# A change to a kernel

A Trainium2 kernel in Tile. Each change is traced through the code before it is run; then its result is given, and at the end why.

## The inputs

From the reference program:

~~~python
kernel_name = 'mk_gnn_ffn_d2_gnn_r16_6a7632'
~~~

The reference program's inputs, by name, type and shape:

~~~text
x: float32 [3125, 256]
src: int32 [50000]
dst: int32 [50000]
L0_gnn_W: float32 [256, 512]
L0_gnn_b: float32 [256]
L0_ffn_Wg: float32 [8, 256]
L0_ffn_bg: float32 [8]
L0_ffn_W1: float32 [8, 1024, 256]
L0_ffn_b1: float32 [8, 1024]
L0_ffn_W2: float32 [8, 256, 1024]
L0_ffn_b2: float32 [8, 256]
L1_gnn_W1: float32 [256, 256]
L1_gnn_W2: float32 [256, 256]
L1_gnn_b: float32 [256]
L1_ffn_router_w: float32 [8, 256]
L1_ffn_w1: float32 [8, 256, 256]
L1_ffn_b1: float32 [8, 256]
L1_ffn_w2: float32 [8, 256, 256]
L1_ffn_b2: float32 [8, 256]
~~~

## The kernel

This version passes the check below. Parts that the changes do not touch are left out, as marked.

~~~python
from contextlib import ExitStack
import concourse.bass as bass
import concourse.tile as tile
from concourse import mybir
from concourse.masks import make_identity
from concourse._compat import with_exitstack
F32 = mybir.dt.float32
F16 = mybir.dt.float16
BF16 = mybir.dt.bfloat16
I32 = mybir.dt.int32
AF = mybir.ActivationFunctionType
OP = mybir.AluOpType
AX = mybir.AxisListType
P = 128
D = 256
N = 3125
T = (N + P - 1) // P
LAST = N - (T - 1) * P
E = 50000
# ... lines 20 to 26 stand in the diff
GC = 20
NK = (E + T * (P - 1)) // P
KC = 416
NE = 8
H = 1024
HC = H // P
KD = D // P
EPS = 1e-5
assert NK <= KC
HALVES = ((0, 14), (14, T))
UNITS = (4, 3)
FIXED = [NE * u for u in UNITS]
SX = 2
XS = 10
def tokens(h):
    t0, t1 = HALVES[h]
    return min(t1 * P, N) - t0 * P
def extra(h):
    each = tokens(h) - UNITS[h] * P
    return max(min(-(-each // (SX * P)) * m, (2 * tokens(h) - m * (UNITS[h] * P - SX * P + 1)) // (SX * P))
               for m in range(1, NE + 1))
assert max(extra(h) for h in range(2)) <= XS
W = 4
GT = P // W
GW = (T * GT + P - 1) // P
SG = GT // 2
B = 32
NB = (E - P) // B + 2
BL = (E + B - 1) // B
def groups(n, size, first=0):
    return [(a, min(a + size, n)) for a in range(first, n, size)]
def run(steps):
    while True:
        try:
            next(steps)
        except StopIteration as end:
            return end.value
def pairs(ap, n):
    return ap[:, :, None, :].to_broadcast([P, ap.shape[1], n // 2, 2])
def in_pairs(ap):
    return ap.rearrange("p m (n i) -> p m n i", i=2)
def broadcast_rows(ap, n):
    return bass.AP(tensor=ap.tensor, offset=ap.offset, ap=[[0, P], [1, n]])
@with_exitstack
def gnn_ffn_kernel(ctx: ExitStack, tc: tile.TileContext, x, src_a, src_d, dst_d, dst_row,
                   gW, gb, fWg, fbg, fW1, fb1, fW2, fb2,
                   hW1, hW2, hb, rW, mw1, mb1, mw2, mb2, out):
    nc = tc.nc
    PSUM = bass.MemoryType.PSUM
    const = ctx.enter_context(tc.tile_pool(name="const", bufs=1))
    keep = ctx.enter_context(tc.tile_pool(name="keep", bufs=1))
    small = ctx.enter_context(tc.tile_pool(name="small", bufs=2))
    psum = ctx.enter_context(tc.tile_pool(name="psum", bufs=2, space=PSUM))
    dram = ctx.enter_context(tc.tile_pool(name="dram", bufs=1, space=bass.MemoryType.DRAM))
    def bank(shape, dtype, tag, bufs=2):
        return psum.tile(shape, dtype, tag=tag, name=tag, bufs=bufs)
    ENGINES = {mybir.EngineType.PE, mybir.EngineType.DVE, mybir.EngineType.Activation,
               mybir.EngineType.Pool, mybir.EngineType.SP}
    in_order = ExitStack()
    in_order.enter_context(tc.manual_schedule(engines=ENGINES))
    X = keep.tile([P, T, D], F32)
    si_all = keep.tile([P, CD], I32)
    nc.sync.dma_start(out=si_all, in_=src_d)
    for a, b in groups(T - 1, 6):
        nc.sync.dma_start(out=X[:, a:b, :], in_=x[a * P:b * P, :].rearrange("(t p) d -> p t d", p=P))
    di_all = keep.tile([P, CD], I32)
    nc.sync.dma_start(out=di_all, in_=dst_d)
    iota_i = const.tile([P, KC], I32)
    nc.gpsimd.iota(iota_i, pattern=[[1, KC]], base=0, channel_multiplier=0)
    ident = const.tile([P, P], F32)
# ... lines 97 to 104 stand in the diff
    nc.gpsimd.iota(rowi, pattern=[[1, 2]], base=0, channel_multiplier=2)
    upwardi = const.tile([P, NE], I32)
    nc.gpsimd.iota(upwardi, pattern=[[-1, NE]], base=NE, channel_multiplier=0)
    before_f = const.tile([P, NE, NE], F32)
    nc.gpsimd.memset(before_f, 1.0)
    nc.gpsimd.affine_select(out=before_f, in_=before_f, compare_op=OP.is_gt, fill=0.0, base=0,
                            pattern=[[1, NE], [-1, NE]], channel_multiplier=0)
    upper = const.tile([P, P], F32)
    nc.gpsimd.memset(upper, 1.0)
    nc.gpsimd.affine_select(out=upper, in_=upper, compare_op=OP.is_gt, fill=0.0, base=0,
                            pattern=[[1, P]], channel_multiplier=-1)
    eps = const.tile([P, 1], F32)
    nc.vector.memset(eps, EPS)
    zero_b = const.tile([P, 2 * D], BF16)
    nc.vector.memset(zero_b, 0.0)
    zeros = zero_b.bitcast(F32)
    nc.vector.memset(X[:, T - 1, :], 0.0)
    nc.sync.dma_start(out=X[:LAST, T - 1, :], in_=x[(T - 1) * P:, :])
    nf = (BL + P - 1) // P
    fi = keep.tile([P, nf], I32)
    nc.vector.memset(fi, 1 << 20)
    iota_f = const.tile([P, KC], F32)
    iota_h = const.tile([P, KC], F16)
    iota_b = const.tile([P, P], BF16)
    before = const.tile([P, NE, NE], BF16)
    upper_b = const.tile([P, P], BF16)
    tile1 = const.tile([P, T, 2], BF16)
    ones_f = const.tile([P, P], F32)
    ones_b = const.tile([P, 1], BF16)
    all_b = const.tile([P, P], BF16)
    row2 = const.tile([P, 2], F32)
    upward = const.tile([P, NE], F32)
    real = const.tile([P, 1], F32)
    node = const.tile([P, T], F32)
    def constants():
        nc.vector.tensor_copy(iota_f, iota_i)
        nc.vector.tensor_copy(iota_h, iota_i)
        nc.vector.tensor_copy(iota_b, iota_i[:, :P])
        nc.vector.tensor_copy(before, before_f)
        nc.vector.tensor_copy(upper_b, upper)
        nc.vector.tensor_copy(tile1, iota_i[:, 1:T + 1, None].to_broadcast([P, T, 2]))
        nc.vector.memset(ones_f, 1.0)
        nc.vector.memset(ones_b, 1.0)
        nc.vector.memset(all_b, 1.0)
        nc.vector.tensor_copy(row2, rowi)
        nc.vector.tensor_copy(upward, upwardi)
        nc.vector.tensor_scalar(real, row2[:, 0:1], float(2 * LAST), None, OP.is_lt)
        nc.vector.tensor_copy(node, nodei)
    of_first = ExitStack()
    fconst = of_first.enter_context(tc.tile_pool(name="fconst", bufs=1, side="right", reuse_waits="tile"))
    gWo = fconst.tile([P, KD, D + 2 * NE], F32)
    nc.scalar.dma_start(out=gWo[:, :, :D], in_=gW[:D, :].rearrange("(k p) o -> p k o", p=P))
    gWn = fconst.tile([P, KD, D + NE], F32)
    nc.scalar.dma_start(out=gWn[:, :, :D], in_=gW[D:, :].rearrange("(k p) o -> p k o", p=P))
    gbc = fconst.tile([P, KD], F32)
    nc.scalar.dma_start(out=gbc, in_=bass.AP(tensor=gb.tensor, offset=gb.offset, ap=[[1, P], [P, KD]]))
    gbt = fconst.tile([P, D], F32)
    nc.scalar.dma_start(out=gbt, in_=broadcast_rows(gb, D))
    fWgt = const.tile([P, KD, NE], F32)
    nc.scalar.dma_start(out=fWgt, in_=fWg.rearrange("(k p) e -> p k e", p=P))
    fbgt = const.tile([P, NE], F32)
    nc.scalar.dma_start(out=fbgt, in_=broadcast_rows(fbg, NE))
    nc.scalar.dma_start(out=fi[:, :nf - 1], in_=bass.AP(tensor=dst_row.tensor, offset=dst_row.offset,
                                                        ap=[[B, P], [B * P, nf - 1]]))
    nc.scalar.dma_start(out=fi[:BL - (nf - 1) * P, nf - 1:],
                        in_=bass.AP(tensor=dst_row.tensor, offset=dst_row.offset + (nf - 1) * B * P,
                                    ap=[[B, BL - (nf - 1) * P], [1, 1]]))
    hW1t = const.tile([P, KD, D], F32)
    nc.scalar.dma_start(out=hW1t, in_=hW1.rearrange("(k p) o -> p k o", p=P))
    hW2t = const.tile([P, KD, D], F32)
    nc.scalar.dma_start(out=hW2t, in_=hW2.rearrange("(k p) o -> p k o", p=P))
    hbt = const.tile([P, D], F32)
    nc.scalar.dma_start(out=hbt, in_=broadcast_rows(hb, D))
    rWt = const.tile([P, KD, NE], F32)
    nc.scalar.dma_start(out=rWt, in_=rW.rearrange("(k p) e -> p k e", p=P))
    wtab = dram.tile([NB, 2, P], I32, name="wtab")
    deg = keep.tile([P, T], F32)
    has = keep.tile([P, T], F32)
    nbr = keep.tile([P, T], I32)
    chunk = keep.tile([P, T], I32)
# ... lines 185 to 199 left out
    ztab = dram.tile([T * P, D + NE], F32, name="ztab")
    mvx = fconst.tile([P, T, 2], F32)
    dev = fconst.tile([P, T], F32)
    gates = fconst.tile([P, 2, NE], F32)
    extra = fconst.tile([P, T, 2 * NE], F32)
    pre = fconst.tile([P, T, NE], F32)
    minus = fconst.tile([P, T], F32)
    hT = fconst.tile([P, T, KD, P], F32)
    def stat(src, mv, t):
        st = small.tile([P, 6], F32, tag="st", name="st", bufs=4)
        nc.vector.bn_stats(st, src)
        nc.vector.bn_aggr(mv[:, t, :], st)
    def root(mv, t0, t1):
        nc.scalar.activation(dev[:, t0:t1] if mv is mvx else mv[:, t0:t1, 1], mv[:, t0:t1, 1], AF.Sqrt, bias=eps)
    def scales(mv, t0, t1):
        nc.vector.reciprocal(mv[:, t0:t1, 1], dev[:, t0:t1] if mv is mvx else mv[:, t0:t1, 1])
        nc.vector.scalar_tensor_tensor(minus[:, t0:t1], mv[:, t0:t1, 0], -1.0, mv[:, t0:t1, 1], OP.mult, OP.mult)
    def normed_by_act(dst, src, mv, t):
        nc.scalar.activation(dst, src, AF.Identity, bias=minus[:, t:t + 1], scale=mv[:, t, 1:2])
    def gate_products(pool):
        WT = pool.tile([P, 2, KD, KD, P], F32, name="WT", bufs=1)
        for w, W in enumerate((gWo, gWn)):
            pt = bank([P, KD, KD, P], F32, "tr")
            for k in range(KD):
                for o in range(KD):
                    nc.tensor.transpose(pt[:, k, o, :], W[:, k, o * P:(o + 1) * P], ident)
            nc.scalar.copy(WT[:, w], pt)
        nc.scalar.copy(gWo[:, :, D + NE:], fWgt)
        yield
        yield
        for w, W in enumerate((gWo, gWn)):
            pg = bank([P, KD, NE], F32, "y")
            for k in range(KD):
                for o in range(KD):
                    nc.tensor.matmul(pg[:, k, :], WT[:, w, k, o, :], fWgt[:, o, :], start=(o == 0),
                                     stop=(o == KD - 1))
            nc.scalar.copy(W[:, :, D:D + NE], pg)
            yield
        ps = bank([P, 2, NE], F32, "y")
        for k in range(KD):
            nc.tensor.matmul(ps[:, 0, :], ones_f, fWgt[:, k, :], start=(k == 0), stop=(k == KD - 1))
        for k in range(KD):
            nc.tensor.matmul(ps[:, 1, :], gbc[:, k:k + 1].to_broadcast([P, P]), fWgt[:, k, :], start=(k == 0),
                             stop=(k == KD - 1))
        nc.scalar.copy(gates, ps)
    turning, ready = {}, {}
    def turn_x(t):
        if t < T:
            pt = bank([P, KD, P], F32, "tr")
            for k in range(KD):
                nc.tensor.transpose(pt[:, k, :], ready[t][:, k * P:(k + 1) * P], ident)
            nc.scalar.copy(hT[:, t], pt)
    def times_w(pool, t):
        if 0 <= t < T:
            po = bank([P, D + NE], F32, "y")
            for k in range(KD):
                nc.tensor.matmul(po, hT[:, t, k, :], gWn[:, k, :], start=(k == 0), stop=(k == KD - 1))
            if t % 2 == 0:
                turning["z"] = pool.tile([P, 2, D + NE], F32, name="zs", bufs=4)
            nc.scalar.copy(turning["z"][:, t % 2, :], po)
            if t % 2 or t == T - 1:
                a = t - t % 2
                nc.sync.dma_start(out=ztab[a * P:(t + 1) * P, :].rearrange("(t p) d -> p t d", p=P),
                                  in_=turning["z"][:, :t + 1 - a, :])
    of_norm = ExitStack()
    xp = of_norm.enter_context(tc.tile_pool(name="front", bufs=1, side="right", reuse_waits="tile"))
    def norm_x(t):
        if t < T:
            ready[t] = xp.tile([P, D], F32, name="xn", bufs=15)
            normed_by_act(ready[t], X[:, t, :], mvx, t)
    def plus_bias(engine, t):
        engine.tensor_add(X[:, t, :], X[:, t, :], gbt)
    with tc.tile_pool(name="edges", bufs=2, reuse_waits="tile") as ep:
        WR = NB // 120
        assert WR * 120 == NB
        wrows = ep.tile([120, WR, 2, P], I32, bufs=1)
        for i, a in enumerate((src_a, dst_row)):
            def edges(first, dims):
                return bass.AP(tensor=a.tensor, offset=a.offset + first, ap=dims + [[1, P]])
            nc.sync.dma_start(out=wrows[:119, :, i, :], in_=edges(0, [[WR * B, 119], [B, WR]]))
# ... lines 280 to 313 stand in the diff
        parts_e = groups(CD, P)
        def edge_rows(a, b):
            pe = bank([P, 2, P], F32, "y")
            nc.tensor.transpose(pe[:b - a, 0, :], sf[:, a:b], ident)
            nc.tensor.transpose(pe[:b - a, 1, :], df[:, a:b], ident)
# ... lines 319 to 345 stand in the diff
                nc.vector.tensor_copy(sf, si_all)
                nc.vector.tensor_scalar(df, di_all, lanef, None, OP.add)
            hot, tiles = hots.pop(g)
# ... lines 349 to 359 stand in the diff
            if g >= lag:
                turn_x(g - lag)
                times_w(xp, g - lag - 1)
            if g % 2 == 0 and g:
                for t in (g - 2, g - 1):
                    norm_x(t)
                    plus_bias(nc.gpsimd, t)
            if g == NG - 2:
                nc.sync.dma_start(out=wtab.rearrange("(p r) i l -> p r i l", p=120), in_=wrows)
            if g > 1 and clears and next(clears[0], 0) == 0:
                clears.pop(0)
        scales(mvx, NG - 1, NG)
        scales(mvx, half, T)
        expo = ep.tile([P, NG, T], I32, bufs=1)
        nc.vector.tensor_scalar(expo, sums[:, :, 1, :].bitcast(I32), 23, None, OP.logical_shift_right)
        gbase = ep.tile([P, NG], F32, bufs=1)
        nc.vector.tensor_scalar(gbase, iota_f[:, :NG], 256.0, None, OP.mult)
        key = ep.tile([P, NG, T], F32, bufs=1)
        nc.vector.scalar_tensor_tensor(key, expo, 0.5, gbase[:, :, None].to_broadcast([P, NG, T]),
                                       OP.is_gt, OP.mult)
        nc.vector.tensor_add(key, key, expo)
        last = ep.tile([P, T], F32, bufs=1)
        nc.vector.tensor_reduce(last, key.rearrange("p g t -> p t g"), AX.X, OP.max)
        lasti = ep.tile([P, T], I32, bufs=1)
        nc.vector.tensor_copy(lasti, last)
        group = ep.tile([P, T], I32, bufs=1)
        nc.vector.tensor_scalar(group, lasti, 8, None, OP.logical_shift_right)
        nc.vector.tensor_scalar(lasti, lasti, 255, None, OP.bitwise_and)
        nc.vector.tensor_scalar(lasti, lasti, -3.0, 0.0, OP.add, OP.max)
        nc.vector.tensor_scalar(lasti, lasti, 3, None, OP.logical_shift_right)
        nc.vector.scalar_tensor_tensor(chunk, group, float(GE), lasti, OP.mult, OP.add)
        nc.vector.tensor_scalar(has, last, 0.5, None, OP.is_gt)
        nc.vector.tensor_reduce(deg, sums[:, :, 0, :].rearrange("p g t -> p t g"), AX.X, OP.add)
        nc.vector.tensor_scalar(deg, deg, 1.0, None, OP.max)
        for t in range(NG, T + 1):
            norm_x(t - 1)
            if t <= HALVES[0][1]:
                plus_bias(nc.gpsimd, t - 1)
            turn_x(t - NG + BESIDE)
            times_w(xp, t - NG + BESIDE - 1)
        for t in range(T + 1 - NG + BESIDE, T + 1):
            turn_x(t)
            times_w(xp, t - 1)
        nc.scalar.activation(deg, deg, AF.Sqrt)
        assert not any(next(c, 1) is None for c in clears)
    of_norm.close()
    def norm_stats(get, tiles_, tag, mv=None):
        n = len(tiles_)
        if mv is None:
            mv = small.tile([P, T, 2], F32, tag="mv" + tag, name="mv" + tag)
        for i, t in enumerate(tiles_):
            st = small.tile([P, 6], F32, tag="st", name="st", bufs=4)
            nc.vector.bn_stats(st, get(t))
            nc.vector.bn_aggr(mv[:, i, :], st)
        nc.scalar.activation(mv[:, :n, 1], mv[:, :n, 1], AF.Sqrt, bias=eps)
        nc.vector.reciprocal(mv[:, :n, 1], mv[:, :n, 1])
        return mv
    def normed(dst, src, mv, i):
        nc.vector.tensor_scalar(dst, src, mv[:, i, 0:1], mv[:, i, 1:2], OP.subtract, OP.mult)
    def last_edges(gp, t, bufs):
        er = gp.tile([P, 2, P], F32, name="er", bufs=bufs)
        nc.gpsimd.indirect_dma_start(
            out=er.rearrange("p i l -> p (i l)"), out_offset=None, in_=etab.rearrange("c i l -> c (i l)"),
            in_offset=bass.IndirectOffsetOnAxis(ap=chunk[:, t:t + 1], axis=0))
        return er
    def pick_edge(pick, i, er, t):
        nc.vector.scalar_tensor_tensor(pick[:, i, :], er[:, 0, :], node[:, t:t + 1], er[:, 1, :],
                                       OP.is_equal, OP.mult)
    def neighbours(gp, pick, t0, t1):
        pmax = gp.tile([P, 5], F32, name="pmax", bufs=2)
        nc.vector.tensor_reduce(pmax[:, :t1 - t0], pick[:, :t1 - t0], AX.X, OP.max)
        nc.vector.tensor_copy(nbr[:, t0:t1], pmax[:, :t1 - t0])
        nc.vector.tensor_scalar(nbr[:, t0:t1], nbr[:, t0:t1], (1 << 12) - 1, None, OP.bitwise_and)
    def near_z(gp, t, bufs):
        z = gp.tile([P, D + NE], F32, name="near", bufs=bufs)
        nc.gpsimd.indirect_dma_start(
            out=z, out_offset=None, in_=ztab,
            in_offset=bass.IndirectOffsetOnAxis(ap=nbr[:, t:t + 1], axis=0))
        return z
    def plus_own(t, by_act):
# ... lines 440 to 450 left out
    def gate_of_own(gp, t0, t1):
# ... lines 452 to 455 left out
        nc.vector.tensor_tensor(part, mvx[:, t0:t1, 0:1].to_broadcast(shape),
# ... lines 457 to 476 left out
    def rank_steps(rp, rank, score, a, b):
# ... lines 478 to 484 left out
        nc.vector.tensor_tensor(tie, other, mine, OP.is_equal)
# ... lines 486 to 522 left out
    def route_steps(r, rp, h, pl, layer, sc=None):
# ... lines 524 to 540 left out
        if r.by_expert:
# ... lines 542 to 545 left out
            nc.vector.tensor_tensor(best, back, lowest[:, :, None].to_broadcast([P, n, NE]), OP.is_equal)
# ... lines 547 to 636 left out
        elif layer == 1:
# ... lines 638 to 640 left out
    def list_steps(r, rp, h, layer, c0, c1):
# ... lines 642 to 646 left out
        qi = rp.tile([P, 2, n], I32, name="qi")
        nc.vector.tensor_scalar(qi, ati, P - 1, None, OP.bitwise_and)
        qb = rp.tile([P, 2, n, 2], BF16, name="qb")
        nc.vector.tensor_copy(qb, qi[:, :, :, None].to_broadcast([P, 2, n, 2]))
        nc.vector.tensor_scalar(qi, ati, 7, None, OP.arith_shift_right)
        cb = rp.tile([P, 2, n, 2], BF16, name="cb")
        nc.vector.tensor_scalar(cb, qi[:, :, :, None].to_broadcast([P, 2, n, 2]), -float(c0), None, OP.add)
        kinds = 5 if r.adds else 2
        if kinds > 2:
            wb = rp.tile([P, 3, 2, n, 2], BF16, name="wb")
            rest = r.weight
            for k in range(3):
                nc.vector.tensor_copy(wb[:, k], rest[:, :, :, None].to_broadcast([P, 2, n, 2]))
                if k < 2:
                    left = rp.tile([P, 2, n], F32, name="left", bufs=2)
                    nc.vector.tensor_sub(left, rest, wb[:, k, :, :, 0])
# ... lines 663 to 670 left out
        for i, a, b in parts:
# ... lines 672 to 674 left out
            nc.vector.tensor_tensor(in_pairs(lane[:, :m]), pairs(qb[:, i, a:b], P),
                                    in_pairs(iota_b[:, None, :].to_broadcast([P, m, P])), OP.is_equal)
            yield
            col = rp.tile([P, min(r.part, n), kinds, nl], BF16, name="col", bufs=2)
            nc.vector.tensor_tensor(in_pairs(col[:, :m, 1, :]), pairs(cb[:, i, a:b], nl),
                                    in_pairs(iota_b[:, None, :nl].to_broadcast([P, m, nl])), OP.is_equal)
            for k in range(2, kinds):
                nc.vector.tensor_tensor(in_pairs(col[:, :m, k, :]), in_pairs(col[:, :m, 1, :]),
                                        wb[:, k - 2, i, a:b, None, :].to_broadcast([P, m, nl // 2, 2]), OP.mult)
            nc.vector.tensor_tensor(in_pairs(col[:, :m, 0, :]), in_pairs(col[:, :m, 1, :]),
# ... lines 685 to 781 left out
    def experts(fp, sets, routed, tabs, weights, nh, act, beside=(), fresh=False, loaded=None, now=None,
# ... lines 783 to 846 left out
        with tc.manual_schedule(engines=ENGINES):
# ... lines 848 to 857 left out
            for k, (h, e, x) in enumerate(sets):
# ... lines 859 to 864 left out
                for c in range(nh):
# ... lines 866 to 871 left out
                    nc.scalar.activation(hid[:, c, :n * P], ph[:, :n * P], act, bias=bt[:, 0, c:c + 1])
# ... lines 873 to 877 left out
                for j in range(n):
# ... lines 879 to 895 left out
                    else:
                        nc.scalar.activation(y, y, AF.Identity, scale=to[2])
# ... lines 898 to 909 left out
    def results(fp, h, ytab, t0, t1, bufs=2):
# ... lines 911 to 944 left out
    def windows():
        with tc.tile_pool(name="windows", bufs=1, reuse_waits="tile") as wp:
# ... lines 947 to 949 left out
            nc.gpsimd.iota(firsti, pattern=[[W, GW * P]], base=0, channel_multiplier=0)
# ... lines 951 to 977 left out
            nc.gpsimd.iota(group, pattern=[[P, GW]], base=0, channel_multiplier=1)
# ... lines 979 to 991 left out
            nc.vector.tensor_tensor(of, of, group[:, :, None].to_broadcast([P, GW, P]), OP.is_equal)
# ... lines 993 to 1005 left out
            for r in range(W):
                same = wp.tile([P, GW, P], F32)
                nc.vector.tensor_scalar(same, lowf, float(r - W), None, OP.is_equal)
# ... lines 1009 to 1035 left out
    def count_edges(hp, t0, t1):
# ... lines 1037 to 1039 left out
        def make(i):
            if i < 2 * t1:
                mine = slice(i * n, (i + 1) * n)
                hq = hp.tile([P, n, P], BF16, name="hq")
                nc.vector.tensor_tensor(in_pairs(hq), pairs(qs[:, mine], P),
                                        in_pairs(iota_b[:, None, :].to_broadcast([P, n, P])), OP.is_equal)
                hc = hp.tile([P, n, C], BF16, name="hc")
                nc.vector.tensor_tensor(in_pairs(hc), pairs(cs[:, mine], C),
                                        in_pairs(iota_b[:, None, :C].to_broadcast([P, n, C])), OP.is_equal)
# ... lines 1049 to 1076 left out
    with tc.tile_pool(name="ffn", bufs=2, reuse_waits="tile") as fp:
# ... lines 1078 to 1083 left out
        with tc.tile_pool(name="gnn", bufs=2, reuse_waits="tile") as gp:
# ... lines 1085 to 1091 left out
            def near(t0, t1):
                for t in range(t0, t1):
                    plus_near(t, near_z(gp, t, 8))
                    stat(X[:, t, :], mv2, t)
            def finish(t0, t1):
                scales(mv2, t0, t1)
# ... lines 1098 to 1118 left out
            root(mv2, 0, 5)
# ... lines 1120 to 1127 left out
            root(mv2, 5, 10)
# ... lines 1129 to 1133 left out
            root(mv2, 10, n)
# ... lines 1135 to 1153 left out
        def first_layer_rest():
            with tc.tile_pool(name="gnn_b", bufs=2, reuse_waits="tile") as gp:
# ... lines 1156 to 1182 left out
                for t0, t1 in spans:
                    for t in range(t0, t1):
                        plus_near(t, z[t])
                        stat(X[:, t, :], mv2, t)
# ... lines 1187 to 1190 left out
                    root(mv2, t0, t1)
# ... lines 1192 to 1201 left out
        def beside_first():
            yield from first_layer_rest()
            of_edges.close()
            with tc.tile_pool(name="route", bufs=1, reuse_waits="tile") as rp:
# ... lines 1206 to 1209 left out
            with tc.tile_pool(name="onehots", bufs=2, reuse_waits="tile") as hp:
# ... lines 1211 to 1227 left out
        def combine_and_split(h):
            for t0, t1 in groups(HALVES[h][1], 2, HALVES[h][0]):
# ... lines 1230 to 1240 left out
                nc.scalar.activation(mv[:, :, 1], mv[:, :, 1], AF.Sqrt, bias=eps)
# ... lines 1242 to 1275 left out
    def dense_steps(gp, t, s, feat, some, emb, sq):
# ... lines 1277 to 1295 left out
        junk = gp.tile([P, D], F32, name="junk", bufs=1)
        yield
        nc.scalar.activation(junk, emb, AF.Square, accum_out=sq)
# ... lines 1299 to 1312 left out
    def spare_rows(pool):
        spares.clear()
        for h in range(2):
            each = pool.tile([P, FIXED[h] + XS * SX], I32, name=f"spare{h}", bufs=1)
            base = HALVES[1 - h][0] * P
            nc.gpsimd.iota(each[:, :FIXED[h]].rearrange("p (e u) -> p e u", e=NE), pattern=[[0, NE], [P, UNITS[h]]],
                           base=base, channel_multiplier=1)
            nc.gpsimd.iota(each[:, FIXED[h]:].rearrange("p (e u) -> p e u", e=XS), pattern=[[0, XS], [P, SX]],
                           base=base, channel_multiplier=1)
            spares.append(each)
    def to_the_end():
# ... lines 1324 to 1327 left out
        gp = finishing.enter_context(tc.tile_pool(name="prod", bufs=1, reuse_waits="tile"))
        sp = finishing.enter_context(tc.tile_pool(name="score2", bufs=1, reuse_waits="tile"))
        with tc.tile_pool(name="ahead2", bufs=2, reuse_waits="tile") as ap2:
# ... lines 1331 to 1344 left out
            def finish_steps(t, s):
# ... lines 1346 to 1365 left out
                if h == 0 and t1 == HALVES[0][1]:
                    with tc.tile_pool(name="route2", bufs=1, reuse_waits="tile") as rp:
# ... lines 1368 to 1408 left out
                to = rp.tile([P, 2, n], F32, name="to")
# ... lines 1410 to 1436 left out
            pairs = groups(T, 2)
            for n, batch in enumerate([pairs[:4]] + [[p] for p in pairs[4:]]):
# ... lines 1439 to 1459 left out
                for a, b in batch:
                    for t in range(a, b):
# ... lines 1462 to 1465 left out
                        if due and t < T - 2:
                            with tc.tile_pool(name="place", bufs=1, reuse_waits="tile") as rp:
# ... lines 1468 to 1473 left out
        def beside_third():
            yield from finish_steps(T - 1, last)
            with tc.tile_pool(name="place", bufs=1, reuse_waits="tile") as rp:
# ... lines 1477 to 1479 left out
            with tc.tile_pool(name="route3", bufs=1, reuse_waits="tile") as rp:
# ... lines 1481 to 1494 left out
        def beside_fourth():
# ... lines 1496 to 1498 left out
            with tc.tile_pool(name="behind", bufs=1, reuse_waits="tile") as zp:
# ... lines 1500 to 1546 left out
        with fits.Else():
            with tc.tile_pool(name="ffn2", bufs=3, reuse_waits="tile") as fp:
                spare_rows(fp)
                routed2[1].by_place = False
                for h in range(2):
                    routed2[h].adds = True
                    with tc.tile_pool(name="route4", bufs=1, reuse_waits="tile") as rp:
                        extra_sets(rp, h, routed2[h], 2)
                    experts(fp, extras_of(h), routed2, tabs2, weights2, KD, AF.Gelu)
    def to_the_end_by_edges():
        with tc.tile_pool(name="ffn", bufs=2, reuse_waits="tile") as fp:
            combine_all(cp, 1, routed1[1], tabs1[1][1], False)
            for h in range(2):
                with tc.tile_pool(name="route4", bufs=1, reuse_waits="tile") as rp:
# ... lines 1561 to 1563 left out
        with tc.tile_pool(name="sorted", bufs=1) as op:
# ... lines 1565 to 1567 left out
            with tc.tile_pool(name="sort", bufs=1) as sp:
                def work(tag, dtype, n=CD):
                    return sp.tile([P, KC], dtype, tag=tag, name=tag)[:, :n]
                def sort_steps():
# ... lines 1572 to 1577 left out
                    hot = sp.tile([P, CD, T], BF16)
                    pcnt = bank([T, CD], F32, "sa", 1)
                    for a, b in groups(CD, 4 * GC):
                        n = b - a
                        nc.vector.tensor_tensor(hot[:, a:b], tb[:, a:b, None].to_broadcast([P, n, T]),
                                                iota_b[:, None, :T].to_broadcast([P, n, T]), OP.is_equal)
                        for c in range(a, b):
                            nc.tensor.matmul(pcnt[:, c:c + 1], hot[:, c, :], ones_b, start=True, stop=True)
# ... lines 1586 to 1615 left out
                    base = work("f3", F32)[:T]
                    nc.vector.tensor_sub(base, run, cnt)
                    nc.vector.tensor_scalar(base, base, start, None, OP.add)
                    place = work("f4", F32)
                    for i, (a, b) in enumerate(groups(CD, GC)):
                        n = b - a
                        spread = sp.tile([T, GC, T], F32, bufs=2)
                        nc.vector.tensor_tensor(spread[:, :n], base[:, a:b, None].to_broadcast([T, n, T]),
                                                ident[:T, None, :T].to_broadcast([T, n, T]), OP.mult)
                        pr = bank([P, GC, T], F32, "tr")
                        nc.tensor.matmul(pr[:, :n], upper_b, hot[:, a:b], start=True, stop=False)
                        nc.tensor.matmul(pr[:, :n], ones_f[:T, :], spread[:, :n], start=False, stop=True)
                        mine = sp.tile([P, GC, T], F32, bufs=2)
                        nc.vector.tensor_tensor(mine[:, :n], pr[:, :n], hot[:, a:b], OP.mult)
# ... lines 1630 to 1651 left out
                    for c in range(CD):
                        a1 = sp.tile([P, P], F16, bufs=3)
                        nc.vector.tensor_scalar(a1, iota_h[:, :P], to_lane[:, c:c + 1], one[:, c:c + 1],
                                                OP.is_equal, OP.mult)
                        a2 = sp.tile([P, P], F16, bufs=3)
                        nc.vector.tensor_scalar(a2, iota_h[:, :P], to_lane[:, c:c + 1], two[:, c:c + 1],
                                                OP.is_equal, OP.mult)
                        kh = sp.tile([P, KC], F16, bufs=3)
                        nc.vector.tensor_scalar(kh, iota_h, to_chunk[:, c:c + 1], None, OP.is_equal)
# ... lines 1661 to 1670 left out
            with tc.tile_pool(name="gnn2", bufs=1) as gp:
# ... lines 1672 to 1685 left out
                for k0, k1 in groups(NK, GK):
                    _, at = nc.values_load_multi_w_load_instructions(
                        dtile[0:1, k0:k1], engines=[mybir.EngineType.DVE], min_val=0, max_val=T - 1,
                        skip_runtime_bounds_check_because="a count of tiles, held to T - 1")
                    for k in range(k0, k1):
# ... lines 1691 to 1695 left out
                        nc.vector.tensor_scalar(to, iota_f[:, :P], local[:, k:k + 1], None, OP.is_equal)
# ... lines 1697 to 1711 left out
        with tc.tile_pool(name="spares", bufs=1, reuse_waits="tile") as pool:
            spare_rows(pool)
            routed2 = []
            for h, (a, b) in enumerate(HALVES):
                with tc.tile_pool(name="score2", bufs=2, reuse_waits="tile") as sp, tc.tile_pool(name="route2", bufs=1, reuse_waits="tile") as rp:
# ... lines 1717 to 1722 left out
            with tc.tile_pool(name="ffn2", bufs=3, reuse_waits="tile") as fp:
# ... lines 1724 to 1774 left out
~~~

## The check

Each version is built for the chip and then run in the instruction-level simulator with its race detector on. The run must end, and the outputs must be finite and agree with the reference within bounds. A version can fail by a data race, a semaphore race, a deadlock, NaN or inf, wrong values, a read of memory that it has not written, or a refusal by the build. The simulator fills memory that was never written with NaN and refuses most reads of bytes that still belong to an earlier tile. Tile gives a tile its slot at its first write; tiles of one tag take their slots in the order in which the code first writes them, while other ready work may be reordered; a deadlock over slots is found when the kernel is built. The race detector takes semaphore waits and drains, with what follows from them, as order. Queue order serves between TensorE's matmuls and transposes, except in the row-tile case below; on another engine it does not order a compute instruction's write after an earlier compute instruction's read, whatever the distance. It also counts as data races, when nothing orders them, two engines on one PSUM bank and 32-partition quadrant, reads included; two matmuls from different row tiles of one tiling mode into one bank and quadrant; and two Pool instructions in which different Q7 cores both read or both write the same 16 partitions, the cores being counted from each operand's start partition. A wait on an engine's compute instruction covers its earlier compute instructions. Most reads of SBUF or PSUM bytes last written under another tensor's name are refused, padding included.

## Change 1, to the kernel above

~~~diff
--- before.py
+++ after.py
@@ -20,7 +20,7 @@
 LA = 1
 CD = (E + P - 1) // P
 GE = 31
-GP = GE + 1
+TP = T + T % 2
 NG = (CD + GE - 1) // GE
 BESIDE = 10
 OWN_AT = (2, 3, 4, 6, 7)
@@ -97,8 +97,8 @@
     make_identity(nc, ident)
     lanei = const.tile([P, 1], I32)
     nc.gpsimd.iota(lanei, pattern=[[0, 1]], base=0, channel_multiplier=1 << 12)
-    wexp = const.tile([P, GP], I32)
-    nc.gpsimd.iota(wexp, pattern=[[8, GP]], base=3, channel_multiplier=0)
+    wexp = const.tile([P, GE], I32)
+    nc.gpsimd.iota(wexp, pattern=[[8, GE]], base=3, channel_multiplier=0)
     nodei = const.tile([P, T], I32)
     nc.gpsimd.iota(nodei, pattern=[[P, T]], base=0, channel_multiplier=1)
     rowi = const.tile([P, 2], I32)
@@ -280,34 +280,34 @@
             nc.sync.dma_start(out=wrows[119:, :WR - 1, i, :], in_=edges(119 * WR * B, [[1, 1], [B, WR - 1]]))
             nc.sync.dma_start(out=wrows[119:, WR - 1, i, :], in_=edges(E - P, [[1, 1]]))
         clears = [c for h in range(2) for c in (clear_steps(tabs1[h][1]),)]
-        spread = ep.tile([P, P, GP], BF16, bufs=1)
-        nc.vector.tensor_copy(spread, iota_i[:, :P, None].to_broadcast([P, P, GP]))
-        nc.vector.tensor_scalar(wexp[:, GE:], wexp[:, GE:], 0, None, OP.mult)
+        iota_2 = ep.tile([P, P], BF16, bufs=1)
+        nc.vector.tensor_copy(iota_2, iota_i[:, :P])
         nc.vector.tensor_scalar(wexp, wexp, 23, None, OP.logical_shift_left)
-        wb = ep.tile([P, GP], BF16, bufs=1)
-        nc.vector.tensor_copy(wb, wexp.bitcast(F32))
+        wb = ep.tile([P, GE, 2], BF16, bufs=1)
+        nc.vector.tensor_copy(wb, wexp.bitcast(F32)[:, :, None].to_broadcast([P, GE, 2]))
         qi = ep.tile([P, NG * GE], I32, bufs=1)
         nc.vector.memset(qi[:, CD:], 0)
         ri = ep.tile([P, NG * GE], I32, bufs=1)
         nc.vector.memset(ri[:, CD:], -1)
-        qb = ep.tile([P, NG, GP], BF16, bufs=1)
-        nc.vector.memset(qb, 0.0)
-        rb = ep.tile([P, NG, GP], BF16, bufs=1)
-        nc.vector.memset(rb, -1.0)
         nc.vector.tensor_scalar(qi[:, :CD], si_all, P - 1, None, OP.bitwise_and)
         nc.vector.tensor_scalar(ri[:, :CD], si_all, 7, None, OP.arith_shift_right)
-        nc.vector.tensor_copy(qb[:, :, :GE], qi.rearrange("p (g c) -> p g c", c=GE))
-        nc.vector.tensor_copy(rb[:, :, :GE], ri.rearrange("p (g c) -> p g c", c=GE))
+        qb = ep.tile([P, NG * GE, 2], BF16, bufs=1)
+        nc.vector.tensor_copy(qb, qi[:, :, None].to_broadcast([P, NG * GE, 2]))
+        rb = ep.tile([P, NG * GE, 2], BF16, bufs=1)
+        nc.vector.tensor_copy(rb, ri[:, :, None].to_broadcast([P, NG * GE, 2]))
         sums = ep.tile([P, NG, 2, T], F32, bufs=1)
         hots = {}
         def one_hots(g):
             if g < NG:
-                hot = ep.tile([P, P, GP], BF16, name="hot", bufs=3)
-                nc.vector.tensor_tensor(hot, qb[:, g, None, :].to_broadcast([P, P, GP]), spread, OP.is_equal)
-                tiles = ep.tile([P, 2, T, GP], BF16, name="tiles", bufs=3)
-                nc.vector.tensor_tensor(tiles[:, 0], rb[:, g, None, :].to_broadcast([P, T, GP]),
-                                        spread[:, :T, :], OP.is_equal)
-                nc.vector.tensor_tensor(tiles[:, 1], tiles[:, 0], wb[:, None, :].to_broadcast([P, T, GP]), OP.mult)
+                a, b = g * GE, (g + 1) * GE
+                hot = ep.tile([P, GE, P], BF16, name="hot", bufs=3)
+                nc.vector.tensor_tensor(in_pairs(hot), pairs(qb[:, a:b], P),
+                                        in_pairs(iota_2[:, None, :].to_broadcast([P, GE, P])), OP.is_equal)
+                tiles = ep.tile([P, GE, 2, TP], BF16, name="tiles", bufs=3)
+                nc.vector.tensor_tensor(in_pairs(tiles[:, :, 0, :]), pairs(rb[:, a:b], TP),
+                                        in_pairs(iota_2[:, None, :TP].to_broadcast([P, GE, TP])), OP.is_equal)
+                nc.vector.tensor_tensor(in_pairs(tiles[:, :, 1, :]), in_pairs(tiles[:, :, 0, :]), pairs(wb, TP),
+                                        OP.mult)
                 hots[g] = hot, tiles
         sf = ep.tile([P, CD], F32, bufs=1)
         df = ep.tile([P, CD], F32, bufs=1)
@@ -319,27 +319,32 @@
             et = ep.tile([P, 2, P], F32, name="et", bufs=4)
             nc.scalar.copy(et[:b - a], pe[:b - a])
             nc.sync.dma_start(out=etab[a:b], in_=et[:b - a])
-        def statistics(t):
-            if t < T:
-                stat(X[:, t, :], mvx, t)
+        sumx = ep.tile([P, T, 3], F32, bufs=1)
+        def sum_x(t):
+            if NG <= t < T:
+                junk = ep.tile([P, D], F32, name="junk", bufs=2)
+                nc.scalar.activation(junk, X[:, t, :], AF.Identity, accum_out=sumx[:, t, 0:1])
+                nc.gpsimd.tensor_scalar(sumx[:, t, 1:2], sumx[:, t, 0:1], -1.0 / D, None, OP.mult)
+                nc.gpsimd.tensor_scalar(mvx[:, t, 0:1], sumx[:, t, 0:1], 1.0 / D, None, OP.mult)
+        def square_x(t):
+            if NG <= t < T:
+                junk = ep.tile([P, D], F32, name="junk", bufs=2)
+                nc.scalar.activation(junk, X[:, t, :], AF.Square, bias=sumx[:, t, 1:2], accum_out=sumx[:, t, 2:3])
+                nc.gpsimd.tensor_scalar(mvx[:, t, 1:2], sumx[:, t, 2:3], 1.0 / D, None, OP.mult)
         one_hots(0)
         constants()
         one_hots(1)
         half = (NG + T) // 2
-        late = {NG - 2: (NG, half), NG - 1: (half, T)}
         lag = NG - BESIDE
         more = gate_products(ep)
         next(more)
         for g in range(NG):
             one_hots(g + 2)
-            statistics(g)
+            stat(X[:, g, :], mvx, g)
             if g % 2 == 0 and g:
                 scales(mvx, g - 2, g)
-            if g >= NG - 2:
-                for t in range(*late[g]):
-                    statistics(t)
-                if g == NG - 1:
-                    scales(mvx, *late[NG - 2])
+            if g == NG - 1:
+                scales(mvx, NG, half)
             if g == 1:
                 lanef = ep.tile([P, 1], F32, bufs=1)
                 nc.vector.tensor_copy(lanef, lanei)
@@ -349,11 +354,15 @@
             n = min(GE, CD - g * GE)
             pg = bank([P, 2, T], F32, "sb" if g % 2 else "sa", 1)
             for j in range(n):
-                nc.tensor.matmul(pg, hot[:, :, j], tiles[:, :, :, j], start=(j == 0), stop=(j == n - 1))
+                nc.tensor.matmul(pg, hot[:, j, :], tiles[:, j, :, :T], start=(j == 0), stop=(j == n - 1))
             root(mvx, g, g + 1)
-            if g >= NG - 2:
-                root(mvx, *late[g])
+            if g == NG - 2:
+                root(mvx, NG, half)
             nc.scalar.copy(sums[:, g], pg)
+            sum_x(NG + g)
+            square_x(NG + g - 1)
+            if g == NG - 1:
+                root(mvx, half, T)
             if 2 <= g < 2 + len(parts_e):
                 edge_rows(*parts_e[g - 2])
             next(more, None)
~~~

### Trace

1. Hunks in order.
 - Constants: `GP` goes; `TP = T + T % 2`.
 - `wexp` shrinks from [P,32] to [P,31].
 - `spread` (8192 bytes) is replaced by `iota_2`. `wb`, `qb`, `rb` become doubled pairs. `hot` becomes [P,GE,P] and `tiles` [P,GE,2,TP], both still bufs=3.
 - `statistics` is replaced for t ≥ NG by `sum_x` and `square_x`, with `sumx` [P,25,3] and `junk` (bufs=2), on ScalarE and Pool. `late` goes.
 - `scales` and `root` calls over (13,19) and (19,25) move. Matmul operands are re-indexed. PSUM tags `sa` and `sb` are untouched.

2. Constants by hand: T = 25, LAST = 53, CD = 391, NG = ceil(391/31) = 13, NG*GE = 403, TP = 26, lag = 3, half = 19. The last group holds 391 − 372 = 19 columns. Slices `a:b` for g = 12 are 372:403, inside `qb` and `rb`.

3. Does anything printed still use `GP`, `late`, `statistics` or the old `spread`? The sort's `spread` is its own tile. No other printed line names them. The left-out lines cannot be checked for `GP`.

4. `wexp`: the iota gives 3 + 8j, at most 243 for j = 30. Shifted left by 23, that is a finite fp32 exponent field. The old column 31 was zeroed and never entered a matmul, so its loss costs nothing. `wexp.bitcast(F32)[:, :, None]` broadcast to [P,31,2] writes all of `wb`, and powers of two are exact in bf16.

5. Who writes `qb` and `rb` before the first read? `qi[:, CD:]` and `ri[:, CD:]` are memset over 12 columns and `[:, :CD]` is written from `si_all`, so all 403 columns exist before the copies with `[:, :, None]`. Both copies precede `one_hots(0)`. Does `one_hots(0)` need `iota_b`, which only `constants()` fills afterwards? It reads `iota_2`, written by `nc.vector.tensor_copy(iota_2, iota_i[:, :P])` from the Pool iota, so the separate tile closes that.

6. `hot` shapes: `in_pairs(hot)` is [P,31,64,2]. `pairs(qb[:, a:b], P)` takes [P,31,2] to [P,31,64,2] with steps 2, 0, 1. The iota side is [P,31,128] with a zero middle step, split into pairs. Each has three free dimensions, as `hq` in `count_edges` has. Values up to 127 are exact in bf16. All start in partition 0, so the two-input quadrant hazard does not arise.

7. `tiles`: `in_pairs(tiles[:, :, 0, :])` is [P,31,13,2], row step 52, inner run 26. `iota_2[:, None, :TP]` supplies 0..25. Real `ri` is at most 24, and padding is −1, so column 25 is written as 0. Plane 1 multiplies plane 0 by `pairs(wb, TP)`, with `wb.shape[1]` = 31. Both planes are fully written before any read. The name `pairs` is rebound only inside `to_the_end`, a separate scope.

8. Matmul: `hot[:, j, :]` is [128 edges,128 lanes] and `tiles[:, j, :, :T]` is [128,2,25] with row step 26. The output `pg` is [128,2,25], 200 bytes in one bank. The old `hot[:, :, j]` and `tiles[:, :, :, j]` held the same values transposed in layout, so each product is the same. Start and stop run j = 0 to n−1, with n = 19 in the last trip.

9. Slots: trip g writes `one_hots(g + 2)`. For g = 1 that is the fourth `hot`, reusing group 0's slot, whose matmuls were coded in trip 0. On the last trips (g = 11, 12) `if g < NG` makes nothing. In code order every slot's readers precede its next writer, so manual order gives no cycle.

10. Space: `spread` −8192, `iota_2` +256, `hot` 3×(7936−8192) = −768, `tiles` 3×(3224−3200) = +72, `wb` +60, `qb` and `rb` 2×(1612−832) = +1560, `sumx` +300, `junk` +2048. The net is about −4.7 KB before padding, so there is no growth.

11. `sum_x` trips: g = 0 gives t = 13, g = 6 gives 19, g = 11 gives 24, g = 12 gives 25 and does nothing. `square_x`: g = 0 gives 12 and is skipped, g = 1 gives 13, g = 12 gives 24. With `stat` on t = 0..12, every tile is covered once.

12. Mathematics: `sumx[...,0]` is the sum; times −1/256 is −mean, and times 1/256 goes to `mvx[:, t, 0:1]`. Square with that bias sums (x−mean)²; over 256 it is the population variance, the quantity the rest expects (`root` adds `eps`). ScalarE computes func(scale·in + bias), so the bias is the right place. The Trainium skill's ScalarE page puts Identity and Square in the 1-ULP budget. For t = 24, X beyond row 53 is zero by the memset, so var = 0 and eps keeps the reciprocal of the root finite.

13. Is X still raw when summed? `plus_bias` in trip g touches g−2 and g−1, reaching 11; after the loop it touches 12 and 13. `sum_x(13)` and `square_x(13)` are coded in trips 0 and 1. The Pool add on X[:,13] is a write after a ScalarE read, which Tile tracks.

14. Roots: `root(mvx, NG, half)` in trip 11 needs squares 13..18, finished by trip 6. It writes `dev[13:19]`; `scales(mvx, NG, half)` reads it in trip 12. `root(mvx, half, T)` stands after `square_x(24)` in trip 12, and `scales(mvx, half, T)` follows the loop. `scales(mvx, NG - 1, NG)` follows `root(mvx, 12, 13)`. `norm_x(12)` comes after all of these. Is any `mvx` or `minus` entry read unwritten? Entries 0..11 come from the even-trip `scales`, 12 from the post-loop one, 13..18 and 19..24 from the two above.

15. Cross-engine chain: the ScalarE accumulator writes `sumx[:, t, 0:1]`, Pool reads it and writes `sumx[:, t, 1:2]`, and ScalarE reads that as a bias. Queue order would not serve, even for the accumulator output. No critical section surrounds these, `manual_schedule` fixes order only, and Tile emits the semaphores from operand accesses. Both Pool outputs start at partition 0, so every Q7 core keeps its own 16 partitions. Pool touches SBUF only, in fp32 with immediates.

16. `junk` rotates two slots written only by ScalarE. Each new tile waits on the release of the old writer, and nobody reads it. Could `sum_x(13)` in trip 0 stall for ever? It waits for the X DMA of tiles 12..17, issued on SP earlier in the code without depending on ScalarE. It is a delay only.

17. Weighing: layout, coverage and order all close. The riskiest new access is the bias `sumx[:, t, 1:2]`, produced on Pool from a ScalarE accumulator; Tile's tracking of that tile closes it, the read being coded one trip later. What remains is the unseen lines and a builder rule on accumulators or access patterns. The forecast is that the version passes.

Verdict before the run: it passes the check (chance of passing: 88 in 100).

### Result

The version passed the check. It also gave the right result on a Trainium2 chip.

## Why change 1 passed

A near version read memory that it had not written, or went out of bounds:

~~~text
RuntimeError: Attempt to read data for sbuf tensor mvx_160 (id: 48) accessed memory that's partially uninitialized
~~~

From that version to this one:

~~~diff
--- before.py
+++ after.py
@@ -359,9 +359,9 @@
             if g == NG - 2:
                 root(mvx, NG, half)
-            elif g == NG - 1:
+            nc.scalar.copy(sums[:, g], pg)
+            sum_x(NG + g)
+            square_x(NG + g - 1)
+            if g == NG - 1:
                 root(mvx, half, T)
-            nc.scalar.copy(sums[:, g], pg)
-            sum_x(NG + g - 1)
-            square_x(NG + g - 2)
             if 2 <= g < 2 + len(parts_e):
                 edge_rows(*parts_e[g - 2])
~~~

The easiest place to break is the handover of variances in the last trip. With NG = 13 and T = 25, `root(mvx, half, T)` reads `mvx[:, 19:25, 1]`. At g = 12 the call `square_x(NG + g - 1)` writes tile 24, and only after it does `if g == NG - 1:` reach the root. `sum_x(NG + g)` supplied that tile's sum and negated mean at g = 11.

The near version called `square_x(NG + g - 2)`. By the end of trip 11 it had reached tile 22. Its `elif g == NG - 1:` placed the root ahead of trip 12's call, which writes tile 23, and no trip wrote tile 24. The root therefore read a partly unwritten range, with the variances of tiles 23 and 24 missing. The message names `mvx_160` as "partially uninitialized". It prints no instruction, so this root is the likely reader.

The deciding rule, from the check, is that for most reads, this root's included, every byte read must be written before the read. Code order matters here because semaphores generated from recorded accesses cannot wait for a write that comes later or never.

The trace in hindsight. The forecast was right. Step 14 decided it: the root over 19..24 stands after `square_x(24)`; step 11 supplied the coverage, with `square_x` ending at tile 24 in trip 12. Step 1 overstates one thing: of the `scales` and `root` calls over (13,19) and (19,25), only `root(mvx, half, T)` changes its place, to after the `sums` copy and `square_x`. The others are rewritten where they stood, and `scales(mvx, half, T)` is not touched. No later step rests on that. Step 17 named the bias `sumx[:, t, 1:2]` as riskiest, while the near version broke on `mvx`; steps 11 and 14 had already closed that. The run settles the doubts over the ScalarE accumulator feeding Pool and the new four-dimension access patterns, and the chip result agrees. Step 3 rested partly on left-out lines for other uses of `GP`; the successful build settles it.

To carry over. When a batched statistic is replaced by staggered per-tile steps inside a loop, compute the index that each trip writes, and check that each range reader stands after the last write of its own range and that the final tile is reached at all.
